# A change to a kernel

A Trainium2 kernel in Tile. Each change is traced through the code before it is run; then its result is given, and at the end why.

## The inputs

The reference program's inputs, by name, type and shape:

~~~text
L0_attn_x: float32 [16, 512, 128]
L0_attn_qkv_w: float32 [384, 128]
L0_attn_qkv_b: float32 [384]
L0_attn_proj_w: float32 [128, 128]
L0_attn_proj_b: float32 [128]
L0_ffn_router_w: float32 [160, 128]
L0_ffn_expert_bias: float32 [160]
L0_ffn_w_gate: float32 [160, 64, 128]
L0_ffn_w_down: float32 [160, 128, 64]
L0_ffn_w_gate_shared: float32 [64, 128]
L0_ffn_w_down_shared: float32 [128, 64]
L0_c: float32 [16, 128]
L0_wmod: float32 [128, 768]
~~~

## The kernel

This version passes the check below. Parts that the changes do not touch are left out, as marked.

~~~python
from contextlib import ExitStack
from collections import deque
from types import SimpleNamespace
import concourse.bass as bass
import concourse.tile as tile
from concourse import mybir
from concourse._compat import with_exitstack
FP = mybir.dt.float32
BF = mybir.dt.bfloat16
I32 = mybir.dt.int32
AF = mybir.ActivationFunctionType
ALU = mybir.AluOpType
AX = mybir.AxisListType
PSUM = bass.MemoryType.PSUM
SA, CA, GA, SB, CB, GB = range(6)
NB = 16
S = 512
D = 128
P = 128
NBLK = S // P
H = 16
HD = 8
HP = 32
GH = P // HP
NG = H // GH
NREP = 4
MROW = 96
VW = 168
E = 160
I = 64
NC = E * I // P
GROUPS = (6, 5, 3, 2)
TOPK = 8
FAR = 1e30
TINY = 1e-30
LAG = 5
PACE, PACE_SLOTS = 1.3, 0.8
AFTER, LATER, AHEAD, SLACK = 0.8, 4.0, 3.0, 3.0
URGENT = 3
EPS = 1e-5
TOPK_EPS = 1e-9
ROUTED = 2.5
SCALE = HD ** -0.5
def slot_blocks(batches):
    return TOPK * NBLK * batches + NC
NKM = slot_blocks(max(GROUPS))
def heads_of(v):
    return v[:, :, 0 : H * (HD + 1)].rearrange("p n (h e) -> p n h e", e=HD + 1)
@with_exitstack
def block_kernel(ctx: ExitStack, tc: tile.TileContext, t: dict, out: bass.AP):
    nc = tc.nc
    PE, SP = mybir.EngineType.PE, mybir.EngineType.SP
    ctx.enter_context(
        tc.manual_schedule(engines={PE, SP, mybir.EngineType.Activation, mybir.EngineType.DVE})
    )
    const = ctx.enter_context(tc.tile_pool(name="const", bufs=1))
    sb = ctx.enter_context(tc.tile_pool(name="sb", bufs=1))
    now = SimpleNamespace(ps=None, pairs=3)
    steps = Steps()
    vec, act = Counted(nc.vector, steps, "vec"), Counted(nc.scalar, steps, "act")
    def load(name, shape, dt=FP, rows=False, pool=const):
        dst = pool.tile(shape, dt, tag=name, name=name)
        nc.sync.dma_start(out=dst, in_=t[name].partition_broadcast(P) if rows else t[name])
        return dst
    def mm(out_, lhsT, rhs, start=True, stop=True, share=1):
        steps.last = nc.tensor.matmul(out_, lhsT=lhsT, rhs=rhs, start=start, stop=stop).ins
        n = 1
        for d in rhs.shape[1:]:
            n *= d
        steps.work(max(n, 64) * (4 if rhs.dtype == FP else 1) / share / 2400)
    def turned(out_, in_, ident):
        steps.last = nc.tensor.transpose(out_, in_, ident).ins
        steps.work(0.11 if in_.dtype == FP else 0.06)
    xs = {}
    def fetch_x(b):
        xs[b] = sb.tile([P, NBLK, D], FP, tag="x", name="x", bufs=5)
        nc.sync.dma_start(out=xs[b], in_=t["x"][b].rearrange("(n p) d -> p n d", p=P))
    fetch_x(0)
    with tc.tile_pool(name="pmod", bufs=1, space=PSUM) as pp, tc.tile_pool(
        name="smod", bufs=1
    ) as sp:
        mod = modulation(nc, t, const, pp, sp)
        wproj = load("wprojT", [D, D])
        bv, bproj = load("bv", [D, 1], pool=sp), load("bproj", [D, 1], pool=sp)
        bias_e = load("bias_e", [1, E], pool=sp)
        gated = const.tile([D, NB], FP, tag="gated", name="gated")
        pb_ = pp.tile([D, 1], FP)
        mm(pb_, wproj, bv)
        nc.vector.tensor_tensor(bproj, pb_, bproj, ALU.add)
        nc.vector.tensor_scalar(gated, mod[:, GA, :], bproj, None, ALU.mult)
        bias3 = const.tile([3, E], BF, tag="bias3", name="bias3")
        three_ = sp.tile([1, 3, E], BF)
# ... lines 93 to 99 left out
    sa = attn.enter_context(tc.tile_pool(name="attn", bufs=1))
    now.ps = attn.enter_context(tc.tile_pool(name="attn_ps", bufs=1, space=PSUM))
    c = SimpleNamespace(
        ident=load("ident", [P, P]),
        wqk=load("wqk", [D, 2, 2, D], pool=sa),
        bqk=load("bqk", [D, 2, 2], pool=sa),
        turn=load("turn", [D, 2, S], pool=sa),
        wv=load("wvT", [D, D], pool=sa),
        identb=load("identb", [P, P], BF),
        mask_q=load("mask_q", [P, 2, P], BF, pool=sa),
# ... lines 110 to 113 left out
    def load_rest():
        c.wrout = load("wroutT", [D, E])
        c.wgs = load("wgsT", [D, I])
        c.wds = load("wdsT", [I, D])
        c.bias_p = load("bias_p", [NC, 2])
        c.ones = load("ones", [P, 1])
        c.earlier = load("earlier", [P, P], BF)
        c.many = load("many", [1, P], BF)
        c.pairs = load("pairs", [NC, 2, NC])
        c.spread = load("spread", [NC, 2, E])
        c.table = load("table", [P, 2, NKM])
    eps = const.tile([P, 1], FP, tag="eps", name="eps")
    nc.vector.memset(eps, EPS)
    minus = const.tile([P, 1], FP, tag="minus", name="minus")
    nc.vector.memset(minus, -1.0)
    zeros = const.tile([P, 2, D], FP, tag="zeros", name="zeros")
    nc.vector.memset(zeros, 0.0)
    def bank2():
        return now.ps.tile([P, 2, S], FP, tag="s", name="s", bufs=now.pairs)
    def bank(shape=None, dt=FP):
        return now.ps.tile(shape or [P, S], dt, tag="o", name="o", bufs=1)
    stat = const.tile([P, 2, NB * NBLK, 2], FP, tag="stat", name="stat")
    def moments(kind, b, blocks):
        for j in blocks:
            six = sb.tile([P, 6], FP, tag="six", name="six", bufs=2)
            vec.bn_stats(six, xs[b][:, j, :])
            vec.bn_aggr(stat[:, kind, b * NBLK + j, :], six)
    def invert(kind, b):
        s = stat[:, kind, b * NBLK : (b + 1) * NBLK, 1]
        act.activation(s, s, AF.Ln, bias=eps)
        act.activation(s, s, AF.Exp, scale=-0.5)
    def offsets(kind, b):
        m = stat[:, kind, b * NBLK : (b + 1) * NBLK, 0]
        s = stat[:, kind, b * NBLK : (b + 1) * NBLK, 1]
        vec.scalar_tensor_tensor(m, m, -1.0, s, ALU.mult, ALU.mult)
    def normalize(y, kind, b):
        for j in range(NBLK):
            n = b * NBLK + j
            act.activation(
                y[:, j, :],
                xs[b][:, j, :],
                AF.Identity,
                bias=stat[:, kind, n, 0:1],
                scale=stat[:, kind, n, 1:2],
            )
    NO_SYNC = mybir.DependencyInfo(mybir.DependencyClass.NoSync, mybir.DependencyReason.DATA)
    SYNC = mybir.DependencyInfo(mybir.DependencyClass.Sync, mybir.DependencyReason.DATA)
    fence = const.tile([1, 8], FP, tag="fence", name="fence")
    behind = []
    def in_order(ins):
        if behind:
            tc.add_manual_dep(ins, behind[-1].name, NO_SYNC, reason="order of issue")
        behind.append(ins)
    def paced():
        mark = nc.gpsimd.memset(fence, 0.0).ins
        if steps.last is not None:
            tc.add_manual_dep(mark, steps.last.name, SYNC, reason="pace")
        in_order(mark)
    def side(op, *args):
        in_order(getattr(nc.gpsimd, op)(*args).ins)
        return LATER
    reps = []
    for i in range(NREP):
        pair = [
            sa.tile([P, GH, S], BF, tag=f"{side_}rep{i}", name=f"{side_}rep{i}") for side_ in "qk"
# ... lines 179 to 184 left out
    vs = [sa.tile([P, NBLK, VW], FP, tag=f"v{i}", name=f"v{i}") for i in range(3)]
# ... lines 186 to 190 left out
    def prepare(b):
# ... lines 192 to 198 left out
        xn = sa.tile([P, NBLK, D], FP, tag="xn", name="xn")
# ... lines 200 to 204 left out
        hT = sa.tile([D, S], FP, tag="hT", name="hT")
# ... lines 206 to 211 left out
    def rotate(b, side_, hT):
        pq = bank2()
        rot = sa.tile([P, 2, S], FP, tag="rot", name="rot", bufs=2)
# ... lines 215 to 228 left out
        three = sa.tile([P, 3, S], BF, tag="three", name="three", bufs=2)
# ... lines 230 to 235 left out
        to = parts[b % 3]
# ... lines 237 to 242 left out
        done[b] = done.get(b, 0) + 1
    def values(b, hT):
        pv = bank2()[:, 0, :].rearrange("p (j d) -> p j d", d=D)
        for j in range(NBLK):
            mm(pv[:, j, :], hT[:, j * P : (j + 1) * P], c.wv)
        act.copy(
            heads_of(vs[b % 3])[:, :, :, 0:HD], pv.rearrange("p j (h d) -> p j h d", d=HD)
        )
        done[b] = done.get(b, 0) + 1
        yield
    def fetch(gg):
        b, g = divmod(gg, NG)
        q, k = (rep[0 : 9 * HD].rearrange("r h t -> r (h t)") for rep in reps[gg % NREP])
        of = parts[b % 3]
        nc.sync.dma_start(out=k, in_=of[1, g].unsqueeze(1).broadcast_to([3 * HD, 3, GH * S]))
        for j in range(3):
            nc.sync.dma_start(out=q[3 * HD * j : 3 * HD * (j + 1)], in_=of[0, g])
# ... lines 260 to 288 left out
    def maxima(gg, heads, spans):
        if gg not in mins:
            mins[gg] = sa.tile([P, NBLK, GH], FP, tag="mins", name="mins", bufs=3)
        s = scores(gg, heads, spans, False)
        for i, c0 in spans:
            vec.tensor_reduce(
                mins[gg][:, i, heads.start : heads.stop],
                s[:, :, c0 : c0 + P * (i + 1)],
                AX.X,
                ALU.max,
                negate=True,
            )
    MAXIMA = (
# ... lines 302 to 307 left out
    def shift(gg):
        m = mins.pop(gg)
        ms = sa.tile([P, NBLK, 3, GH], BF, tag="ms", name="ms", bufs=2)
# ... lines 311 to 318 left out
        mT = sa.tile([3 * GH, S], BF, tag="mT", name="mT", bufs=2)
# ... lines 320 to 323 left out
    WEIGHTS = {0: (0, 0), 3: (1, 0), 1: (1, P), 2: (2, 0)}
    EXPS = (
# ... lines 326 to 331 left out
    pts = [
        sa.tile([P, GH, n], FP, tag=f"pT{i}", name=f"pT{i}") for i, n in enumerate((S, S, 2 * P))
    ]
    def exponentials(gg, heads, spans):
        s = scores(gg, heads, spans, True)
        pT = pts[WEIGHTS[spans[0][0]][0]]
        act.activation(pT[:, heads.start : heads.stop, :], s, AF.Exp, scale=SCALE)
    def weighted(gg, i, av):
        b, g = divmod(gg, NG)
# ... lines 341 to 351 left out
    def collect(g, avs, att):
# ... lines 353 to 356 left out
        rs = sb.tile([P, NBLK, GH], FP, tag="rs", name="rs")
        vec.reciprocal(rs, wide_[:, :, :, HD])
        n = HD * GH
        vec.tensor_tensor(
            att[:, :, g * n : (g + 1) * n].rearrange("p j (h d) -> p j h d", d=HD),
            wide_[:, :, :, 0:HD],
            rs.unsqueeze(3).broadcast_to([P, NBLK, GH, HD]),
            ALU.mult,
        )
    def project(b, att):
# ... lines 367 to 369 left out
        aT = sb.tile([D, S], FP, tag="gT", name="aT")
        act.copy(aT, pt)
        yield
        py = bank2()[:, 0, :]
        mm(py, c.wproj, aT)
        yT = sb.tile([D, S], FP, tag="gT", name="yT")
        act.activation(
            yT, py, AF.Identity, bias=gated[:, b : b + 1], scale=mod[:, GA, b : b + 1]
        )
        yield
        pt = bank2()[:, 0, :]
        for j in range(NBLK):
            turned(pt[:, j * P : (j + 1) * P], yT[:, j * P : (j + 1) * P], c.ident)
        vec.tensor_tensor(xs[b], xs[b], pt.rearrange("p (j d) -> p j d", d=D), ALU.add)
        nc.sync.dma_start(out=rest[b], in_=xs[b])
    rest = [tc.dram_tile([P, NBLK, D], FP, name=f"rest{b}") for b in range(NB)]
    rows = [tc.dram_tile([P, NBLK, D], FP, name=f"rows{b}") for b in range(NB)]
    class Group:
        def __init__(self, g):
            self.g, self.size, self.first = g, GROUPS[g], sum(GROUPS[:g])
            self.tb = NBLK * self.size
            self.nk = slot_blocks(self.size)
            self.nq = self.nk // 4
            self.scale = sb.tile([P, self.tb], FP, tag=f"scale{g}", name="scale")
            self.idx = sb.tile([P, self.tb, TOPK], I32, tag=f"idx{g}", name="idx")
            self.shift = sb.tile([P, self.nk, 2], FP, tag=f"shift{g}", name="shift")
            self.pid = sb.tile([1, self.nq, 9], I32, tag=f"pid{g}", name="pid")
            self.away = sb.tile(
                [P, -(-2 * self.nk // P), P], BF, tag=f"away{g}", name="away"
            )
            self.m, self.before = [], []
            self.xg = tc.dram_tile([self.nk * P, D], FP, name=f"xg{g}")
            self.yg = tc.dram_tile([self.nk * P, D], FP, name=f"yg{g}")
        def clear(self, k):
            view = self.xg.rearrange("(p n) d -> p n d", p=P)[:, k : k + 4, :]
            nc.sync.dma_start(
                out=view.rearrange("p (a n) d -> p a n d", a=2),
                in_=zeros.unsqueeze(1).broadcast_to([P, 2, 2, D]),
            )
    def route(gr, i):
        b = gr.first + i
        for j in range(0, NBLK, 2):
            moments(1, b, (j, j + 1))
            yield
# ... lines 414 to 417 left out
        row = sb.tile([P, 2, D], FP, tag="row", name="row")
        act.copy(row, pr)
        yield
        offsets(1, b)
        yield
        h = sb.tile([P, NBLK, D], FP, tag="h", name="h")
        normalize(h, 1, b)
        xs.pop(b)
        yield
        full = [P, NBLK, D]
        side("tensor_tensor", h, h, row[:, 1:2, :].broadcast_to(full), ALU.mult)
        yield side("tensor_tensor", h, h, row[:, 0:1, :].broadcast_to(full), ALU.add) + 1.5
        nc.sync.dma_start(out=rows[b], in_=h)
# ... lines 431 to 433 left out
        hT = sb.tile([D, S], FP, tag="hT2", name="hT2")
        act.copy(hT, pt)
        yield
        pl = bank2()[:, :, 0 : 2 * E]
        for j in range(NBLK):
            to = pl[:, j // 2, j % 2 * E : (j % 2 + 1) * E]
            mm(to, hT[:, j * P : (j + 1) * P], c.wrout, j % 2 == 0, False)
            mm(to, c.onesb[0:3, :], bias3, False, j % 2 == 1)
        key = sb.tile([P, NBLK, E], FP, tag="prob", name="prob")
        act.activation(
            key.rearrange("p (a j) e -> p a (j e)", a=2), pl, AF.Exp, scale=-1.0
        )
        act.activation(key, key, AF.Identity, bias=minus, scale=-1.0)
        yield
        top = sb.tile([P, NBLK, TOPK], FP, tag="top", name="top")
        for j in range(NBLK):
            vec.max(top[:, j, :], key[:, j, :])
            vec.match_replace(
                out=key[:, j, :], in_to_replace=top[:, j, :], in_values=key[:, j, :], imm_value=1.0
# ... lines 453 to 455 left out
        m = sb.tile([P, NBLK, E], BF, tag="m", name="m", bufs=max(GROUPS) + 2)
# ... lines 457 to 459 left out
        before = sb.tile([P, E], BF, tag="before", name="before", bufs=max(GROUPS) + 3)
        if i == 0:
            vec.memset(before, 0.0)
            gr.before.append(before)
            before = sb.tile([P, E], BF, tag="before", name="before", bufs=max(GROUPS) + 3)
        two = sb.tile([P, 2, E], BF, tag="two", name="two")
# ... lines 466 to 470 left out
        rs = gr.scale[:, i * NBLK : (i + 1) * NBLK]
        vec.reciprocal(top, top)
        vec.tensor_reduce(rs, top, AX.X, ALU.add, negate=True)
        vec.tensor_scalar(rs, rs, TOPK_EPS, None, ALU.add)
        vec.reciprocal(rs, rs)
        vec.tensor_scalar(rs, rs, ROUTED, None, ALU.mult)
    def place(gr):
        tmp = lambda shape, dt, tag: sb.tile(shape, dt, tag=tag, name=tag)
        nk = gr.nk
        pc = bank([NC, 2])
        for a in range(2):
            mm(
# ... lines 483 to 485 left out
            )
        num = tmp([NC, 6], FP, "num")
        whole = tmp([NC, 1], I32, "whole")
        vec.tensor_copy(num[:, 0:1], pc[:, 0:1])
        vec.tensor_tensor(num[:, 1:2], num[:, 0:1], pc[:, 1:2], ALU.add)
        vec.tensor_scalar(whole, num[:, 1:2], float(P - 1), None, ALU.add)
        vec.tensor_scalar(whole, whole, 7, None, ALU.arith_shift_right)
        vec.tensor_scalar(num[:, 2:3], whole, 1.0, None, ALU.max)
        blocks, slots = c.table[:, 0, :nk], c.table[:, 1, :nk]
        yield "o"
        pe = bank([NC, 2])
        for a in range(2):
            mm(pe[:, a : a + 1], c.pairs[:, a, :], num[:, 2:3])
        edge = tmp([NC, 2], FP, "edge")
        vec.tensor_copy(edge, pe)
        vec.tensor_scalar(num[:, 3:4], edge[:, 0:1], float(P), None, ALU.mult)
        vec.tensor_tensor(num[:, 4:5], num[:, 0:1], num[:, 3:4], ALU.add)
        vec.tensor_tensor(num[:, 5:6], num[:, 1:2], num[:, 3:4], ALU.add)
        yield "o"
        pb = bank([1, E])
        for n, col in enumerate((3, 0)):
            mm(pb, num[:, col : col + 1], c.spread[:, n, :], n == 0, n == 1)
        first = tmp([1, 2, E], I32, "first")
        digits = tmp([1, 2, E], BF, "digits")
        vec.tensor_scalar(first[:, 0, :], pb, 1.0, None, ALU.add)
# ... lines 511 to 513 left out
        yield "o"
        pair = tmp([NC, 2, NKM], FP, "of")
        ended, of = pair[:, 0, :nk], pair[:, 1, :nk]
        vec.tensor_scalar(ended, blocks[:NC, :], edge[:, 1:2], None, ALU.is_ge)
        vec.tensor_scalar(of, blocks[:NC, :], edge[:, 0:1], None, ALU.is_ge)
        vec.tensor_tensor(of, of, ended, ALU.subtract)
        yield "o"
        pp_ = bank([1, nk])
        mm(pp_, c.ones[:NC, :], ended)
        pid = gr.pid[:, : gr.nq, :]
        four = pp_.rearrange("o (q j) -> o q j", j=4)
        vec.tensor_scalar(pid[:, :, 1:5], four, float(NC - 1), None, ALU.min)
        vec.tensor_scalar(pid[:, :, 0:1], four[:, :, 0:1], float(NC - 4), None, ALU.min)
        vec.tensor_tensor(
            pid[:, :, 5:9],
            pid[:, :, 1:5],
            pid[:, :, 0:1].broadcast_to([1, gr.nq, 4]),
            ALU.subtract,
        )
        yield
        for i in range(gr.size):
            m = gr.m[i]
            eight = tmp([P, NBLK, TOPK], FP, "eight")
            key = tmp([P, NBLK, E], FP, "key")
            pk = bank2()[:, :, 0 : 2 * E]
            for j in range(NBLK):
# ... lines 540 to 542 left out
                for n, (w, r) in enumerate(terms):
                    to = pk[:, j // 2, j % 2 * E : (j % 2 + 1) * E]
                    mm(to, w, r, j % 2 == 0 and n == 0, j % 2 == 1 and n == len(terms) - 1)
            vec.tensor_tensor(
                key.rearrange("p (a j) e -> p a (j e)", a=2),
                pk,
                m.rearrange("p (a j) e -> p a (j e)", a=2),
                ALU.mult,
            )
            yield
            for j in range(NBLK):
                vec.max(eight[:, j, :], key[:, j, :])
            yield
            at = gr.idx[:, NBLK * i : NBLK * (i + 1), :]
            low = tmp([P, 2, NBLK, TOPK], I32, "low")
            vec.tensor_scalar(at, eight, 1.0, None, ALU.subtract)
            vec.tensor_scalar(low[:, 0], at, P - 1, 2, ALU.bitwise_and, ALU.logical_shift_left)
# ... lines 560 to 565 left out
        yield "o"
        lim = gr.shift[:, :nk, :]
        for a in range(2):
            pl = bank([P, nk])
            mm(pl, num[:, 4 + a : 5 + a].broadcast_to([NC, P]), of)
            vec.tensor_tensor(lim[:, :, a], pl, slots, ALU.is_gt)
            yield "o"
        vec.tensor_tensor(lim[:, :, 1], lim[:, :, 1], lim[:, :, 0], ALU.subtract)
        vec.tensor_scalar(lim, lim, 1.0, FAR, ALU.subtract, ALU.mult)
        flat = tmp([P, 2 * NKM], BF, "flat")[:, : 2 * nk]
        vec.tensor_copy(flat, lim.rearrange("p n a -> p (n a)"))
        yield "o"
        pa = bank([P, -(-2 * NKM // P) * P], BF)
        for n, c0 in enumerate(range(0, 2 * nk, P)):
            k = min(P, 2 * nk - c0)
            turned(pa[:k, n * P : (n + 1) * P], flat[:, c0 : c0 + k], c.identb)
            vec.tensor_copy(gr.away[:k, n, :], pa[:k, n * P : (n + 1) * P])
        yield "o"
        for a in range(2):
            pl = bank([P, nk])
            mm(pl, c.bias_p[:, a : a + 1].broadcast_to([NC, P]), of)
            vec.tensor_tensor(lim[:, :, a], pl, lim[:, :, a], ALU.add)
            yield "o"
    scatters = deque()
    next_rows = deque()
    def look_ahead():
        if scatters:
            gr, i = scatters.popleft()
            h = sb.tile([P, NBLK, D], FP, tag="hs", name="hs", bufs=2)
            nc.sync.dma_start(out=h, in_=rows[gr.first + i])
            next_rows.append((gr, i, h))
    def scattering():
        while True:
            while not next_rows:
                look_ahead()
                yield None
            gr, i, h = next_rows.popleft()
            look_ahead()
            for j in range(NBLK):
                for k in range(TOPK):
                    paced()
                    s = nc.gpsimd.indirect_dma_start(
                        out=gr.xg,
                        out_offset=bass.IndirectOffsetOnAxis(
                            ap=gr.idx[:, NBLK * i + j, k : k + 1], axis=0
# ... lines 611 to 616 left out
                    in_order(s)
                    left[gr.g] -= 1
                    yield s
    left = [GROUPS[g] * NBLK * TOPK for g in range(len(GROUPS))]
    moe = SimpleNamespace(sb=None)
    class Quad:
        def __init__(self, gr, q):
            self.gr, self.q = gr, q
            self.rows = slice(4 * q * P, 4 * (q + 1) * P)
        def numbers(self, engine, at, n, top):
            return nc.values_load_multi_w_load_instructions(
                self.gr.pid[0:1, self.q, at : at + n],
                engines=[engine],
                min_val=0,
                max_val=top,
                skip_runtime_bounds_check_because="it counts pairs, and is clipped",
            )[1]
        def load(self):
            self.xs = moe.sb.tile([P, 4, D], FP, tag="xs", name="xs", bufs=4)
            nc.sync.dma_start(
                out=self.xs, in_=self.gr.xg[self.rows, :].rearrange("(p n) d -> p n d", n=4)
            )
        def load_down(self):
            (p0,) = self.numbers(SP, 0, 1, NC - 4)
            self.wd = moe.sb.tile([P, 4, D], FP, tag="wd", name="wd", bufs=5)
            nc.sync.dma_start(out=self.wd, in_=t["wdT"][:, bass.ds(p0, 4), :])
        def turn(self):
            pt = now.ps.tile([P, S], FP, tag="turn", name="turn")
            for j in range(4):
                turned(pt[:, j * P : (j + 1) * P], self.xs[:, j, :], c.ident)
            self.xT = moe.sb.tile([P, S], FP, tag="xT", name="xT", bufs=3)
            act.copy(self.xT, pt)
        def name_up(self):
            self.pids = self.numbers(PE, 1, 4, NC - 1)
        def up(self):
            pu = bank2().rearrange("p a (j n) -> p (a j) n", j=2)
            for j in range(4):
                mm(
                    pu[:, j, 0 : P + 2],
                    self.xT[:, j * P : (j + 1) * P],
                    wg[:, bass.ds(self.pids[j], 1), :].rearrange("p o n -> p (o n)"),
                    j % 2 == 0,
                    False,
                )
                n, k = divmod(4 * self.q + j, P // 2)
                rows_ = min(P, 2 * self.gr.nk - n * P)
                mm(
                    pu[:, j, 0:P].rearrange("p (a i) -> p a i", a=2),
                    self.gr.away[:rows_, n, :],
                    c.identb[:rows_, 2 * k : 2 * k + 2].unsqueeze(2).broadcast_to([rows_, 2, I]),
                    False,
                    j % 2 == 1,
                )
            if self.q % 2 == 0:
                self.z = moe.sb.tile([P, 2, 4, 2], FP, tag="z", name="z", bufs=3)
            else:
                self.z = self.other.z
            vec.tensor_tensor(
                self.z[:, self.q % 2],
                pu[:, :, P : P + 2],
                self.gr.shift[:, 4 * self.q : 4 * self.q + 4, :],
                ALU.add,
            )
            self.u = moe.sb.tile([P, 4, P], FP, tag="su", name="su", bufs=3)
            act.activation(self.u, pu[:, :, 0:P], AF.Silu)
        def begin_weights(self):
            if self.q % 2 == 0:
                return
            z = moe.sb.tile([P, 2, 4], FP, tag="z1", name="z1", bufs=3)
            self.w = moe.sb.tile([P, 2, 4], FP, tag="w", name="w", bufs=4)
            self.other.w = self.w
            self.s = moe.sb.tile([P, 2, 4], FP, tag="sz", name="sz", bufs=3)
            vec.tensor_tensor(z, self.z[:, :, :, 0], self.z[:, :, :, 1], ALU.max)
            vec.tensor_scalar(self.w, z, 0.0, TINY, ALU.is_equal, ALU.mult)
            vec.tensor_tensor(z, z, self.w, ALU.add)
            vec.reciprocal(self.w, z)
            act.activation(self.s, z, AF.Silu)
        def end_weights(self):
            if self.q % 2:
                vec.tensor_tensor(self.w, self.w, self.s, ALU.mult)
        def back(self):
            pt = now.ps.tile([P, S], FP, tag="back", name="back")
            for j in range(4):
                turned(pt[:, j * P : (j + 1) * P], self.u[:, j, :], c.ident)
            self.hT = moe.sb.tile([P, S], FP, tag="hwT", name="hwT", bufs=3)
            vec.tensor_copy(self.hT, pt)
        def name_down(self):
            self.at = self.numbers(PE, 5, 4, 3)
        def down(self):
            py = now.ps.tile([P, S], FP, tag="down", name="down")
            for j in range(4):
                mm(
                    py[:, j * D : (j + 1) * D],
                    self.hT[:, j * P : (j + 1) * P],
                    self.wd[:, bass.ds(self.at[j], 1), :].rearrange("p o n -> p (o n)"),
                )
            y = moe.sb.tile([P, 4, D], FP, tag="y", name="y", bufs=3)
            vec.tensor_tensor(
                y,
                py.rearrange("p (n d) -> p n d", d=D),
                self.w[:, self.q % 2].unsqueeze(2).broadcast_to([P, 4, D]),
                ALU.mult,
            )
            nc.sync.dma_start(
                out=self.gr.yg[self.rows, :].rearrange("(p n) d -> p n d", n=4), in_=y
            )
    residual = {}
    def shared_expert(b):
        xr = moe.sb.tile([P, NBLK, D], FP, tag="xr", name="xr", bufs=4)
        nc.sync.dma_start(out=xr, in_=rest[b])
        h = moe.sb.tile([P, NBLK, D], FP, tag="hr", name="hr")
        nc.sync.dma_start(out=h, in_=rows[b])
        yield "o"
        pg = bank([P, D])
        mm(pg, mod[:, GB, b : b + 1].broadcast_to([D, P]), c.ident)
        gate = moe.sb.tile([P, D], FP, tag="gate", name="gate", bufs=4)
        act.copy(gate, pg)
        yield "o"
        pt = bank()
        for j in range(NBLK):
            turned(pt[:, j * P : (j + 1) * P], h[:, j, :], c.ident)
        hT = moe.sb.tile([D, S], FP, tag="hrT", name="hrT")
        act.copy(hT, pt)
        wdg = moe.sb.tile([I, D], FP, tag="wdg", name="wdg")
        vec.tensor_tensor(wdg, c.wds, gate[0:I, :], ALU.mult)
        yield "o"
        ph = bank()[:I, :]
        mm(ph, c.wgs, hT)
        us = moe.sb.tile([I, S], FP, tag="us", name="us")
        act.activation(us, ph, AF.Silu)
        yield "o"
        py = bank([P, NBLK, D])
        for j in range(NBLK):
            mm(py[:, j, :], us[:, j * P : (j + 1) * P], wdg)
        vec.tensor_tensor(xr, xr, py, ALU.add)
        residual[b] = xr, gate
    gathers, sums = deque(), deque()
    def gathering():
        while True:
            while not gathers:
                yield None
            gr, i, j = gathers.popleft()
            got = moe.sb.tile([P, TOPK, D], FP, tag="got", name="got", bufs=LAG + 2)
            for k in range(TOPK):
                paced()
                s = nc.gpsimd.indirect_dma_start(
                    out=got[:, k, :],
                    out_offset=None,
                    in_=gr.yg,
                    in_offset=bass.IndirectOffsetOnAxis(
                        ap=gr.idx[:, NBLK * i + j, k : k + 1], axis=0
                    ),
                ).ins
                in_order(s)
                yield s
            sums.append((gr, i, j, got))
    def combine(gr, i, j, got):
# ... lines 774 to 777 left out
        vec.scalar_tensor_tensor(
# ... lines 779 to 781 left out
            gate,
            ALU.mult,
            ALU.mult,
        )
        vec.tensor_tensor(xr[:, j, :], xr[:, j, :], got[:, 2, :], ALU.add)
        if j == NBLK - 1:
            nc.sync.dma_start(out=out[b].rearrange("(n p) d -> p n d", p=P), in_=xr)
    NGG = NB * NG
    groups = [Group(g) for g in range(len(GROUPS))]
    clears = deque((gr, k) for gr in groups for k in range(0, gr.nk, 4))
    wg = const.tile([D, NC, P + 2], FP, tag="wg", name="wg")
    placed, atts, collected = set(), {}, set()
    def stream(*sources):
        return next((s for s in map(next, sources) if s is not None), None)
    scatter = scattering()
    class Pacer:
        def __init__(self, pace, *sources):
            self.pace, self.sources, self.due = pace, sources, steps.now
        def __call__(self):
            while steps.now >= self.due:
                self.due = max(self.due, steps.now - 4 * self.pace) + self.pace
                if stream(*self.sources) is None:
                    break
    def collecting(gg, avs):
        b, g = divmod(gg, NG)
        if g == 0:
            atts[b] = sb.tile([P, NBLK, D], FP, tag="att", name="att")
        collect(g, avs, atts[b])
        collected.add(gg)
        if g == NG - 1:
            steps.add(2, projecting(b), AFTER)
        yield
    def projecting(b):
        yield from project(b, atts.pop(b))
        (gr,) = (gr for gr in groups if gr.first <= b < gr.first + gr.size)
        steps.add(4, routing(gr, b - gr.first), AFTER)
    def routing(gr, i):
        yield from route(gr, i)
        if i == gr.size - 1:
            steps.add(5, placing(gr), AFTER, "o")
    def placing(gr):
        while gr.g and gr.g - 1 not in placed:
            yield "o"
        yield from place(gr)
        placed.add(gr.g)
    def need(there):
        while not there():
            if not steps.tick():
                steps.skip()
    class Behind:
        gg = av = None
    behind_ = Behind()
    def late(i):
        gg, av = behind_.gg, behind_.av
        if gg is None:
            return
        weighted(gg, i, av)
        if i == 2:
            need(lambda: gg == 0 or gg - 1 in collected)
            avs = sb.tile([P, S], FP, tag="avs", name="avs")
            act.copy(avs, av)
            steps.add(1, collecting(gg, avs), steps.behind() + AFTER, "o")
    def attend(gg, pacer):
        def e(n):
            return lambda: exponentials(gg, *EXPS[n])
        def m(n):
            return lambda: gg + 2 < NGG and maxima(gg + 2, *MAXIMA[n])
        def shift_next():
            if gg + 2 < NGG:
                steps.add(0, shift(gg + 2), steps.behind())
        def w(i):
            return lambda: late(i)
        def first():
            behind_.gg, behind_.av = gg, now.ps.tile([P, S], FP, tag="av", name="av")
            weighted(gg, 0, behind_.av)
        order = (m(0), e(0), m(1), e(1), w(1), m(2), w(3), e(2), m(3), w(2), m(4), e(3), e(4), first)
        need(lambda: gg in shifted)
        for n, item in enumerate(order):
            item()
            if n == 10:
                shift_next()
            if n % 4 == 1 and clears:
                gr, k = clears.popleft()
                gr.clear(k)
            steps.tick()
            pacer()
        if gg + NREP < NGG:
            need(lambda: done.get((gg + NREP) // NG) == 3)
            fetch(gg + NREP)
    nc.scalar.preload_act_table_set("natural_log_exp_and_others")
# ... lines 872 to 874 left out
    steps.add(3, prepare(0))
    need(lambda: done.get(0) == 3)
    fetch(0)
    fetch(1)
    steps.add(3, prepare(1))
    for gg in range(2):
# ... lines 881 to 884 left out
        if gg == 0:
            fetch(2)
            fetch(3)
    need(lambda: done.get(1) == 3)
    pacer = Pacer(PACE, scatter)
    for gg in range(NGG):
        b, g = divmod(gg, NG)
        if g == 0 and b + 2 < NB:
            steps.add(3, prepare(b + 2))
        if g == 2 and b + 3 < NB:
            need(lambda: b < 2 or b - 2 not in xs)
            fetch_x(b + 3)
        attend(gg, pacer)
        k = (gg - 41) // 2
        if gg % 2 and 0 <= k < 8:
            sl = slice(k * NC // 8, (k + 1) * NC // 8)
            nc.sync.dma_start(out=wg[:, sl, :], in_=t["wgT"][:, sl, :])
    for i in (1, 3, 2):
        late(i)
        steps.tick()
    attn.close()
    moe.sb = ctx.enter_context(tc.tile_pool(name="moe", bufs=1))
    now.ps = ctx.enter_context(tc.tile_pool(name="moe_ps", bufs=1, space=PSUM))
    now.pairs = 2
    gather = gathering()
    pacer = Pacer(PACE_SLOTS, scatter, gather)
    quads = [Quad(gr, q) for gr in groups for q in range(gr.nq)]
    for even, odd in zip(quads[::2], quads[1::2]):
        even.other, odd.other = odd, even
    shares = deque((gr.first + i) for gr in groups for i in range(gr.size))
    shared_last, gathered_last = None, -1
    def prepare_sums():
        nonlocal shared_last, gathered_last
        if gathers:
            gathered_last = gathers[0][0].first + gathers[0][1]
        if shares and shares[0] <= gathered_last + 1 and (
            shared_last is None or shared_last in residual
        ):
            shared_last = shares.popleft()
            steps.add(1, shared_expert(shared_last))
    def add_up(most):
        while len(sums) > most:
            b = sums[0][0].first + sums[0][1]
            while b not in residual:
                prepare_sums()
                if not steps.tick():
                    steps.skip()
            combine(*sums.popleft())
    for i in range(-3, len(quads) + 7):
        for stage, q in (
            ("load", i + 3),
            ("load_down", i - 3),
            ("name_up", i - 1),
            ("name_down", i - 5),
            ("end_weights", i - 4),
            ("begin_weights", i - 3),
            ("turn", i),
            ("up", i - 2),
            ("back", i - 4),
            ("down", i - 6),
        ):
            if not 0 <= q < len(quads):
                continue
            quad = quads[q]
            if stage == "load" and quad.q == 0:
                need(lambda: quad.gr.g in placed)
                while left[quad.gr.g]:
                    stream(scatter)
            getattr(quad, stage)()
            if stage == "down" and quad.q == quad.gr.nq - 1:
                gathers.extend((quad.gr, k, j) for k in range(quad.gr.size) for j in range(NBLK))
        prepare_sums()
        steps.tick()
        pacer()
        add_up(LAG)
    while stream(gather) is not None:
        steps.tick()
        add_up(2)
        prepare_sums()
    add_up(0)
class Counted:
    def __init__(self, engine, steps, name):
        self.engine, self.steps, self.name = engine, steps, name
        self.rate, self.fixed = (960, 0.15) if name == "vec" else (1200, 0.22)
    def __getattr__(self, op):
        def call(*args, **kwargs):
            n = 1
            for a in (*args, *kwargs.values()):
                k = 1
                for d in getattr(a, "shape", ())[1:]:
                    k *= d
                n = max(n, k)
            us = n / self.rate * (6 if op == "reciprocal" else 1) + self.fixed
            self.steps.follow(self.name, us)
            return getattr(self.engine, op)(*args, **kwargs)
        return call
class Steps:
    def __init__(self):
        self.now = self.free = 0.0
        self.ends = {"vec": 0.0, "act": 0.0}
        self.all, self.last = [], None
    def work(self, us):
        self.now = max(self.now + us, *(e - AHEAD for e in self.ends.values()))
    def follow(self, name, us):
        self.ends[name] = max(self.ends[name], self.now + 0.3) + us
    def behind(self):
        return max(0.0, max(self.ends.values()) - self.now)
    def add(self, rank, steps, delay=0.0, kind=None):
        self.all.append([rank, self.now + delay, kind, steps])
        self.all.sort(key=lambda s: s[0])
    def tick(self, most=2):
        ran = 0
        for s in list(self.all):
            if ran == most:
                break
            if s[1] > self.now or (s[2] == "o" and self.free > self.now):
                continue
            if s[0] > URGENT and self.behind() > SLACK and self.now - s[1] < 2 * AHEAD:
                continue
            what = next(s[3], self)
            after = self.now + self.behind()
            if s[2] == "o":
                self.free = after + 0.3
            if what is self:
                self.all.remove(s)
            else:
                s[1] = after + (what if isinstance(what, float) else AFTER)
                s[2] = what if what == "o" else None
            ran += 1
        return ran
    def skip(self):
        self.now = max(
            self.now + 0.1, min(max(s[1], self.free if s[2] else 0.0) for s in self.all)
        )
def modulation(nc, t, const, pp, sp):
    cT = sp.tile([D, NB], FP, name="cT")
    wmod = sp.tile([D, 6 * D], FP, name="wmod")
    nc.sync.dma_start(out=cT, in_=t["cT"])
    nc.sync.dma_start(out=wmod, in_=t["wmod"])
    mod = const.tile([D, 6, NB], FP, tag="mod", name="mod")
    sc = sp.tile([D, NB], FP)
    nc.scalar.activation(sc, cT, AF.Silu)
    pm = pp.tile([D, 6, NB], FP)
# ... lines 1028 to 1034 left out
    for k in (GA, GB):
        g = mod[:, k, :]
        sign = sp.tile([D, NB], FP)
        nc.vector.tensor_scalar(sign, g, 0.0, 2.0, ALU.is_ge, ALU.mult)
        nc.vector.tensor_scalar(sign, sign, 1.0, None, ALU.subtract)
        mag = sp.tile([D, NB], FP)
# ... lines 1041 to 1045 left out
_OUT = (NB, S, D)
def _dims():
    import numpy as np
    return np.tile(np.repeat(np.arange(HD), GH), NG)
def _constants():
# ... lines 1051 to 1059 left out
    turn = np.stack(
        [
            np.concatenate([cos, cos])[_dims()],
            np.concatenate([-sin, sin])[_dims()],
        ],
        1,
    )
    above = np.triu(np.ones((P, P), np.float32), k=1) * np.float32(-1e30)
    pair, expert = np.arange(NC), np.arange(E)
    slot, block = np.arange(P), np.arange(NKM)
    return {
# ... lines 1071 to 1081 left out
        "table": np.stack(
            [np.tile(block, (P, 1)), slot[:, None] + P * block[None, :]], 1
# ... lines 1084 to 1089 left out
def kernel(**inputs):
# ... lines 1091 to 1125 left out
    for name, v in arrays.items():
        v = np.ascontiguousarray(v)
        given[f"in_{name}"] = v
        aps[name] = nc.dram_tensor(
            f"in_{name}", v.shape, mybir.dt.from_np(v.dtype), kind="ExternalInput"
        ).ap()
    out = nc.dram_tensor("out", _OUT, FP, kind="ExternalOutput").ap()
# ... lines 1133 to 1137 left out
~~~

## The check

Each version is built for the chip and then run in the instruction-level simulator with its race detector on. The run must end, and the outputs must be finite and agree with the reference within bounds. A version can fail by a data race, a semaphore race, a deadlock, NaN or inf, wrong values, a read of memory that it has not written, or a refusal by the build. The simulator fills memory that was never written with NaN and refuses most reads of bytes that still belong to an earlier tile. Tile gives a tile its slot at its first write; tiles of one tag take their slots in the order in which the code first writes them, while other ready work may be reordered; a deadlock over slots is found when the kernel is built.

## Change 1, to the kernel above

~~~diff
--- before.py
+++ after.py
@@ -33,7 +33,7 @@
 TOPK = 8
 FAR = 1e30
 TINY = 1e-30
-LAG = 5
+LAG = 4
 PACE, PACE_SLOTS = 1.3, 0.8
 AFTER, LATER, AHEAD, SLACK = 0.8, 4.0, 3.0, 3.0
 URGENT = 3
@@ -44,6 +44,8 @@
 def slot_blocks(batches):
     return TOPK * NBLK * batches + NC
 NKM = slot_blocks(max(GROUPS))
+def spare(batches):
+    return 8 if batches > 1 else 6
 def heads_of(v):
     return v[:, :, 0 : H * (HD + 1)].rearrange("p n (h e) -> p n h e", e=HD + 1)
 @with_exitstack
@@ -384,6 +386,7 @@
         nc.sync.dma_start(out=rest[b], in_=xs[b])
     rest = [tc.dram_tile([P, NBLK, D], FP, name=f"rest{b}") for b in range(NB)]
     rows = [tc.dram_tile([P, NBLK, D], FP, name=f"rows{b}") for b in range(NB)]
+    somes = const.tile([1, len(GROUPS)], I32, tag="somes", name="somes")
     class Group:
         def __init__(self, g):
             self.g, self.size, self.first = g, GROUPS[g], sum(GROUPS[:g])
@@ -394,6 +397,7 @@
             self.idx = sb.tile([P, self.tb, TOPK], I32, tag=f"idx{g}", name="idx")
             self.shift = sb.tile([P, self.nk, 2], FP, tag=f"shift{g}", name="shift")
             self.pid = sb.tile([1, self.nq, 9], I32, tag=f"pid{g}", name="pid")
+            self.some = somes[:, g : g + 1]
             self.away = sb.tile(
                 [P, -(-2 * self.nk // P), P], BF, tag=f"away{g}", name="away"
             )
@@ -401,7 +405,10 @@
             self.xg = tc.dram_tile([self.nk * P, D], FP, name=f"xg{g}")
             self.yg = tc.dram_tile([self.nk * P, D], FP, name=f"yg{g}")
         def clear(self, k):
-            view = self.xg.rearrange("(p n) d -> p n d", p=P)[:, k : k + 4, :]
+            to = self.xg
+            if k < 0:
+                to, k = self.yg[4 * P * (self.nq - spare(self.size)) :, :], -4 - k
+            view = to.rearrange("(p n) d -> p n d", p=P)[:, k : k + 4, :]
             nc.sync.dma_start(
                 out=view.rearrange("p (a n) d -> p a n d", a=2),
                 in_=zeros.unsqueeze(1).broadcast_to([P, 2, 2, D]),
@@ -522,6 +529,8 @@
         mm(pp_, c.ones[:NC, :], ended)
         pid = gr.pid[:, : gr.nq, :]
         four = pp_.rearrange("o (q j) -> o q j", j=4)
+        n0 = nk - 4 * spare(gr.size)
+        vec.tensor_scalar(gr.some, pp_[:, n0 : n0 + 1], float(NC), None, ALU.is_lt)
         vec.tensor_scalar(pid[:, :, 1:5], four, float(NC - 1), None, ALU.min)
         vec.tensor_scalar(pid[:, :, 0:1], four[:, :, 0:1], float(NC - 4), None, ALU.min)
         vec.tensor_tensor(
@@ -623,6 +632,7 @@
         def __init__(self, gr, q):
             self.gr, self.q = gr, q
             self.rows = slice(4 * q * P, 4 * (q + 1) * P)
+            self.alone = False
         def numbers(self, engine, at, n, top):
             return nc.values_load_multi_w_load_instructions(
                 self.gr.pid[0:1, self.q, at : at + n],
@@ -631,20 +641,25 @@
                 max_val=top,
                 skip_runtime_bounds_check_because="it counts pairs, and is clipped",
             )[1]
+        ALONE = {"xs": "a", "xT": "b", "su": "a", "wd": "c", "hwT": "b", "y": "a"}
+        def tile(self, shape, tag, bufs):
+            if self.alone:
+                return moe.sb.tile(shape, FP, tag=self.ALONE.get(tag, "alone_" + tag), name=tag)
+            return moe.sb.tile(shape, FP, tag=tag, name=tag, bufs=bufs)
         def load(self):
-            self.xs = moe.sb.tile([P, 4, D], FP, tag="xs", name="xs", bufs=4)
+            self.xs = self.tile([P, 4, D], "xs", 4)
             nc.sync.dma_start(
                 out=self.xs, in_=self.gr.xg[self.rows, :].rearrange("(p n) d -> p n d", n=4)
             )
         def load_down(self):
             (p0,) = self.numbers(SP, 0, 1, NC - 4)
-            self.wd = moe.sb.tile([P, 4, D], FP, tag="wd", name="wd", bufs=5)
+            self.wd = self.tile([P, 4, D], "wd", 5)
             nc.sync.dma_start(out=self.wd, in_=t["wdT"][:, bass.ds(p0, 4), :])
         def turn(self):
             pt = now.ps.tile([P, S], FP, tag="turn", name="turn")
             for j in range(4):
                 turned(pt[:, j * P : (j + 1) * P], self.xs[:, j, :], c.ident)
-            self.xT = moe.sb.tile([P, S], FP, tag="xT", name="xT", bufs=3)
+            self.xT = self.tile([P, S], "xT", 3)
             act.copy(self.xT, pt)
         def name_up(self):
             self.pids = self.numbers(PE, 1, 4, NC - 1)
@@ -667,8 +682,8 @@
                     False,
                     j % 2 == 1,
                 )
-            if self.q % 2 == 0:
-                self.z = moe.sb.tile([P, 2, 4, 2], FP, tag="z", name="z", bufs=3)
+            if self.alone or self.q % 2 == 0:
+                self.z = self.tile([P, 2, 4, 2], "z", 3)
             else:
                 self.z = self.other.z
             vec.tensor_tensor(
@@ -677,28 +692,32 @@
                 self.gr.shift[:, 4 * self.q : 4 * self.q + 4, :],
                 ALU.add,
             )
-            self.u = moe.sb.tile([P, 4, P], FP, tag="su", name="su", bufs=3)
+            self.u = self.tile([P, 4, P], "su", 3)
             act.activation(self.u, pu[:, :, 0:P], AF.Silu)
         def begin_weights(self):
-            if self.q % 2 == 0:
+            if self.q % 2 == 0 and not self.alone:
                 return
-            z = moe.sb.tile([P, 2, 4], FP, tag="z1", name="z1", bufs=3)
-            self.w = moe.sb.tile([P, 2, 4], FP, tag="w", name="w", bufs=4)
-            self.other.w = self.w
-            self.s = moe.sb.tile([P, 2, 4], FP, tag="sz", name="sz", bufs=3)
-            vec.tensor_tensor(z, self.z[:, :, :, 0], self.z[:, :, :, 1], ALU.max)
-            vec.tensor_scalar(self.w, z, 0.0, TINY, ALU.is_equal, ALU.mult)
-            vec.tensor_tensor(z, z, self.w, ALU.add)
-            vec.reciprocal(self.w, z)
-            act.activation(self.s, z, AF.Silu)
+            of = slice(self.q % 2, self.q % 2 + 1) if self.alone else slice(0, 2)
+            z = self.tile([P, 2, 4], "z1", 3)
+            self.w = self.tile([P, 2, 4], "w", 4)
+            if not self.alone:
+                self.other.w = self.w
+            self.s = self.tile([P, 2, 4], "sz", 3)
+            z, w = z[:, of], self.w[:, of]
+            vec.tensor_tensor(z, self.z[:, of, :, 0], self.z[:, of, :, 1], ALU.max)
+            vec.tensor_scalar(w, z, 0.0, TINY, ALU.is_equal, ALU.mult)
+            vec.tensor_tensor(z, z, w, ALU.add)
+            vec.reciprocal(w, z)
+            act.activation(self.s[:, of], z, AF.Silu)
         def end_weights(self):
-            if self.q % 2:
-                vec.tensor_tensor(self.w, self.w, self.s, ALU.mult)
+            if self.q % 2 or self.alone:
+                of = slice(self.q % 2, self.q % 2 + 1) if self.alone else slice(0, 2)
+                vec.tensor_tensor(self.w[:, of], self.w[:, of], self.s[:, of], ALU.mult)
         def back(self):
             pt = now.ps.tile([P, S], FP, tag="back", name="back")
             for j in range(4):
                 turned(pt[:, j * P : (j + 1) * P], self.u[:, j, :], c.ident)
-            self.hT = moe.sb.tile([P, S], FP, tag="hwT", name="hwT", bufs=3)
+            self.hT = self.tile([P, S], "hwT", 3)
             vec.tensor_copy(self.hT, pt)
         def name_down(self):
             self.at = self.numbers(PE, 5, 4, 3)
@@ -710,7 +729,7 @@
                     self.hT[:, j * P : (j + 1) * P],
                     self.wd[:, bass.ds(self.at[j], 1), :].rearrange("p o n -> p (o n)"),
                 )
-            y = moe.sb.tile([P, 4, D], FP, tag="y", name="y", bufs=3)
+            y = self.tile([P, 4, D], "y", 2)
             vec.tensor_tensor(
                 y,
                 py.rearrange("p (n d) -> p n d", d=D),
@@ -720,6 +739,21 @@
             nc.sync.dma_start(
                 out=self.gr.yg[self.rows, :].rearrange("(p n) d -> p n d", n=4), in_=y
             )
+    def spare_quads(gr):
+        some = nc.values_load_multi_w_load_instructions(
+            gr.some, min_val=0, max_val=1,
+            skip_runtime_bounds_check_because="it is the result of a comparison",
+        )[1][0]
+        with tc.If(some != 0):
+            for q in range(gr.nq - spare(gr.size), gr.nq):
+                quad = Quad(gr, q)
+                quad.alone = True
+                for stage in ("load", "load_down", "turn", "name_up", "up", "name_down"):
+                    getattr(quad, stage)()
+                quad.begin_weights()
+                quad.end_weights()
+                quad.back()
+                quad.down()
     residual = {}
     def shared_expert(b):
         xr = moe.sb.tile([P, NBLK, D], FP, tag="xr", name="xr", bufs=4)
@@ -789,6 +823,7 @@
     NGG = NB * NG
     groups = [Group(g) for g in range(len(GROUPS))]
     clears = deque((gr, k) for gr in groups for k in range(0, gr.nk, 4))
+    clears.extend((gr, -4 - 4 * k) for gr in groups for k in range(spare(gr.size)))
     wg = const.tile([D, NC, P + 2], FP, tag="wg", name="wg")
     placed, atts, collected = set(), {}, set()
     def stream(*sources):
@@ -908,7 +943,7 @@
     now.pairs = 2
     gather = gathering()
     pacer = Pacer(PACE_SLOTS, scatter, gather)
-    quads = [Quad(gr, q) for gr in groups for q in range(gr.nq)]
+    quads = [Quad(gr, q) for gr in groups for q in range(gr.nq - spare(gr.size))]
     for even, odd in zip(quads[::2], quads[1::2]):
         even.other, odd.other = odd, even
     shares = deque((gr.first + i) for gr in groups for i in range(gr.size))
@@ -951,7 +986,8 @@
                 while left[quad.gr.g]:
                     stream(scatter)
             getattr(quad, stage)()
-            if stage == "down" and quad.q == quad.gr.nq - 1:
+            if stage == "down" and quad.q == quad.gr.nq - spare(quad.gr.size) - 1:
+                spare_quads(quad.gr)
                 gathers.extend((quad.gr, k, j) for k in range(quad.gr.size) for j in range(NBLK))
         prepare_sums()
         steps.tick()
~~~

### Trace

1. The hunks in order.
   - `LAG` 5→4: tag `got` goes from 7 to 6 slots.
   - `spare()` is new.
   - `somes` [1,4] I32 in `const`, with `self.some` a one-column view of it.
   - `clear`: a negative `k` clears the tail of `yg`.
   - `place`: a DVE comparison writes `gr.some`.
   - `Quad`: `alone` flag, helper `tile`, one-slot tags `a`, `b`, `c` and `alone_*`; `z`, `w`, `s` sliced by `of`; `y` 3→2 slots.
   - `spare_quads`: register load and `tc.If` around whole quads.
   - `clears` extended, `quads` shortened, `spare_quads` called before `gathers.extend`.

2. Counts. NC = 160*64/128 = 80, and `slot_blocks` gives nk = 272, 240, 176, 144 and nq = 68, 60, 44, 36. Every group size exceeds 1, so `spare` is 8 each time. The regular quads number 60, 52, 36, 28. All are even, so `zip(quads[::2], quads[1::2])` still pairs even `q` with the following odd `q` of the same group. The last regular index is nq-9, which matches `quad.gr.nq - spare(quad.gr.size) - 1`.

3. Is the tail of `yg` always written before a gather reads it? The tail is 4*128*8 = 4096 rows; `(p n) d` gives n = 32. The added `k` values are -4, -8, ..., -32, and `-4 - k` gives 0, 4, ..., 28, so `k : k + 4` covers 0..31. There were 208 clears and now there are 240. `n % 4 == 1` over 14 items hits n = 1, 5, 9, 13, so 64 `attend` calls offer 256 pops. All 240 are issued, the `xg` ones first. The slice and rearrange have the form that the `yg` store already uses. Tail rows are therefore zero or overwritten by a spare quad.

4. Can a token sit in the tail when `some` is 0? `ended` is 1 where the block index is at or past the pair's end, and `pp_` sums it over 80 pairs. Column n0 = nk-32 (240 for group 0) is the first tail block. If its sum is 80, every pair ended before it, so no slot there is used; otherwise `is_lt` gives 1. The boundary is exact: n0 = 4*(nq-8) is also the first row block of the first spare quad.

5. Is the comparison legal? DVE reads one PSUM tensor, `pp_[:, n0 : n0 + 1]`, and writes I32 in SBUF on partition 0. The neighbouring clip to `pid` reads the same bank before the next `yield`, so the single `o` bank is not handed on early. Group g's column of `somes` is written by `place(gr)`. The read in `spare_quads` follows `need(lambda: quad.gr.g in placed)` for that group's first load, long before its last `down`.

6. The one-slot tags, by hand for a spare quad. `load` writes `xs` in `a`; `load_down` writes `wd` in `c`; `turn` reads `xs` and writes `xT` in `b`; `up` reads `xT` and writes `u` into `a`, whose only reader was `turn`. `back` reads `u` and writes `hT` into `b`, whose last reader was `up`. `down` reads `hT` and `wd`, then writes `y` into `a` after `back`. The next quad's `xs` waits for the `y` store, issued earlier on SP. Each first write comes after the previous occupant's last use in code order. Does any engine meet a wait on its own later instruction? None does over eight trips, so this closes without a cycle.

7. Half-written small tiles. For q = 60, `of` is slice(0,1): `up` writes `self.z[:, 0]`, and `begin_weights` reads `self.z[:, of, :, 0]`. The operations on `z`, `w` and `s` use that same half, and `down` reads `self.w[:, self.q % 2]`. For q = 61 it is half 1 throughout. The NaN half is never read. `self.other` is not set on a spare quad, but both uses are guarded by `alone`. Regular odd quads use slice(0,2), the old arithmetic.

8. PSUM inside the block. `s` has two slots of two banks; `turn`, `back`, `down` and `o` have one bank each, 8 in all. At the call, regular stages have already emitted the readers of their PSUM tiles, and no generator step is run inside `tc.If`. `away` index for q = 67: 4*67+3 = 271, divmod by 64 gives n = 4, inside the 5 columns of group 0; rows are min(128, 544-512) = 32, k = 15, columns 30..31. In bounds.

9. Does `LAG` 4 starve `got`? After `add_up(4)` four tiles may wait in `sums` with a fifth in progress. A pacer call issues about five gathers at most because of `steps.now - 4 * self.pace`, and a tile needs eight. So at most one tile completes and one more starts: six live, six slots. The jump in `steps.now` from eight spare quads is under the same cap. The final loop empties to 2. `y` at two slots only makes `down` wait for an earlier store, with no circular use.

10. Space. Freed: 4096 (`got`) + 2048 (`y`). Added: 3*2048, 160 for `alone_z`, `alone_z1`, `alone_w`, `alone_sz`, and 32 for `somes` when padded. Net +192 bytes in the second phase. Printed tags: `const` about 52160 (with 256 assumed for `onesb`, and `wg` at 41600), `sb` about 70784, `moe` about 89248, giving 212192. The Trainium skill puts usable SBUF at about 208 KiB (SBUF page), or 212992. That leaves some hundreds of bytes for tags on left-out lines; the earlier version had 192 more. A refusal needs hidden tags within that 192-byte band, which is possible but narrow. The attention phase grows only by `somes`.

11. The branch itself. `spare_quads` names no engines in the load, so every engine is meant to get the value; `[1][0]` takes the single value of a [1,1] operand. Branch bodies touch SP, PE, ACT and DVE. Register use is one value for SP and eight for PE per quad, with short lives. Tile orders the block as a unit and generates its waits. Gathers are queued after the call and read `gr.yg`, so the dependency on tail stores and clears is tracked.

12. What of `paced()` after the block? `steps.last` may be the last matmul inside `tc.If`, and `tc.add_manual_dep(mark, steps.last.name, SYNC, ...)` names it from outside. If the block is skipped, would the mark wait for ever? Ordinary tile dependencies cross the same border, such as the next `turn` tile after the block's transposes, so waits on a skipped block must already be provided for. That closes the data side; a manually named edge is not shown to be treated otherwise, and some risk stays.

13. Forecast. No certain fault was found. The riskiest new access is the gather over the tail of `yg` with the branch untaken; the added `clears.extend` line fills those rows, and the `some` comparison leaves the branch untaken only when no index points to them. The remaining doubts are the narrow space margin and the manual edge into the conditional block. A pass is expected.

Verdict before the run: it passes the check (chance of passing: 71 in 100).

### Result

The version passed the check. It also gave the right result on a Trainium2 chip.

## Why change 1 passed

A near version deadlocked:

~~~text
DeadlockException: Deadlock detected!
Tile z_17499 (needed by I-17466, BassTileConditionalBlock from kernel.py::744) is waiting for a slot of tag 'z' (without tag= or offset=, a tile's tag is its name) of pool 'moe' (bufs=3); only 1 of that tag's slots is held (by z_17357), but this control-flow block can't start until as many are free as its body uses.
If the tiles on a line above must be live at the same time, raise bufs= for their tag or give some of them another tag.
  line 1165, in kernel: with tile.TileContext(nc) as tc:
~~~

From that version to this one:

~~~diff
--- before.py
+++ after.py
@@ -406,5 +406,8 @@
             self.yg = tc.dram_tile([self.nk * P, D], FP, name=f"yg{g}")
         def clear(self, k):
-            view = self.xg.rearrange("(p n) d -> p n d", p=P)[:, k : k + 4, :]
+            to = self.xg
+            if k < 0:
+                to, k = self.yg[4 * P * (self.nq - spare(self.size)) :, :], -4 - k
+            view = to.rearrange("(p n) d -> p n d", p=P)[:, k : k + 4, :]
             nc.sync.dma_start(
                 out=view.rearrange("p (a n) d -> p a n d", a=2),
@@ -642,5 +645,5 @@
         def tile(self, shape, tag, bufs):
             if self.alone:
-                return moe.sb.tile(shape, FP, tag=self.ALONE[tag], name=tag)
+                return moe.sb.tile(shape, FP, tag=self.ALONE.get(tag, "alone_" + tag), name=tag)
             return moe.sb.tile(shape, FP, tag=tag, name=tag, bufs=bufs)
         def load(self):
@@ -681,5 +684,5 @@
                 )
             if self.alone or self.q % 2 == 0:
-                self.z = moe.sb.tile([P, 2, 4, 2], FP, tag="z", name="z", bufs=3)
+                self.z = self.tile([P, 2, 4, 2], "z", 3)
             else:
                 self.z = self.other.z
@@ -696,9 +699,9 @@
                 return
             of = slice(self.q % 2, self.q % 2 + 1) if self.alone else slice(0, 2)
-            z = moe.sb.tile([P, 2, 4], FP, tag="z1", name="z1", bufs=3)
-            self.w = moe.sb.tile([P, 2, 4], FP, tag="w", name="w", bufs=4)
+            z = self.tile([P, 2, 4], "z1", 3)
+            self.w = self.tile([P, 2, 4], "w", 4)
             if not self.alone:
                 self.other.w = self.w
-            self.s = moe.sb.tile([P, 2, 4], FP, tag="sz", name="sz", bufs=3)
+            self.s = self.tile([P, 2, 4], "sz", 3)
             z, w = z[:, of], self.w[:, of]
             vec.tensor_tensor(z, self.z[:, of, :, 0], self.z[:, of, :, 1], ALU.max)
@@ -821,4 +824,5 @@
     groups = [Group(g) for g in range(len(GROUPS))]
     clears = deque((gr, k) for gr in groups for k in range(0, gr.nk, 4))
+    clears.extend((gr, -4 - 4 * k) for gr in groups for k in range(spare(gr.size)))
     wg = const.tile([D, NC, P + 2], FP, tag="wg", name="wg")
     placed, atts, collected = set(), {}, set()
~~~

The block could most easily have broken at its entry. The near version's message gives the reason: this control-flow block can't start until as many slots of tag `z` are free as its body uses.

There, spare quads took `z` from the regular tag (`tag="z"`, `bufs=3`), and eight of them use all three slots. One slot was held, by `z_17357`. The code shows whose it was likely to be. For group 0 the last regular quad is 59, so `spare_quads` runs at `i = 65`, after `up` of quad 63 (numbers are places in `quads`, so 60 to 63 are the first four quads of group 1). The pair 62/63 shares one `z`, read last by `begin_weights` of quad 63 at `i = 66`, behind the block. The block waited for a reader queued after it. The message gives no quad numbers.

This version takes `z` from `self.tile([P, 2, 4, 2], "z", 3)`, and `tile` names it with `self.ALONE.get(tag, "alone_" + tag)`. Regular quads never use `a`, `b`, `c` or `alone_*`, so those slots are free at entry. The `w` hunk removes a like risk: the pair 60/61 keeps `w` until `down` of quad 61 at `i = 67`. No version with only `z` moved is shown.

The tail clears decide what `yg` holds when the branch is untaken; this message does not test them.

The trace in hindsight. The forecast was right. The counts recompute: 240 clears against 256 pops, six `got` slots, and 212192 bytes on the step's own assumption for `onesb`.

The real risk was closed only in part. Step 6 followed the one-slot tags inside the block, and step 7 the `alone` guards; neither compared the block's tags with slots that regular quads hold across the call. Step 11 says that Tile orders the block as a unit but does not draw the consequence for slots at entry.

Step 10 guessed at left-out tags and step 12 at a manual edge out of the block. The pass settles the build-side doubts: the space sufficed and no deadlock was found.

To carry over. When a conditional block is placed among software-pipelined stages, check for each pool tag its body uses how many slots are held at entry by tiles whose last reader is queued after the block. A tag used only inside the block keeps those slots out of the count.
